# A change to a kernel

A Trainium2 kernel in raw Bass. Each change is traced through the code before it is run; then its result is given, and at the end why.

## The inputs

From the reference program:

~~~python
kernel_name = 'mk_adj_ffn_d1_adj_256_fb2ed0'
~~~

The reference program's inputs, by name, type and shape:

~~~text
x: float32 [64, 256, 256]
adj: float32 [64, 256, 256]
L0_gnn_epsilon: float32 []
L0_gnn_W1: float32 [256, 1024]
L0_gnn_b1: float32 [1024]
L0_gnn_rms_weight: float32 [1024]
L0_gnn_W2: float32 [1024, 256]
L0_gnn_b2: float32 [256]
L0_ffn_Wt: float32 [1024, 256]
L0_ffn_bt: float32 [1024]
L0_ffn_sl_cvx: float32 [1024, 8]
L0_ffn_of_cvx: float32 [1024, 8]
L0_ffn_sl_ccv: float32 [1024, 8]
L0_ffn_of_ccv: float32 [1024, 8]
L0_ffn_alpha: float32 [1024]
L0_ffn_Wc: float32 [256, 1024]
L0_ffn_bc: float32 [1024]
L0_ffn_Wg: float32 [256, 1024]
L0_ffn_bg: float32 [1024]
L0_ffn_Wd: float32 [1024, 256]
L0_ffn_bd: float32 [256]
~~~

## The kernel

This version passes the check below. Parts that the changes do not touch are left out, as marked.

~~~python
from contextlib import ExitStack
import concourse.bass as bass
from concourse import mybir
P = 128
F32 = mybir.dt.float32
BF16 = mybir.dt.bfloat16
ALU = mybir.AluOpType
ACT = mybir.ActivationFunctionType
ds = bass.ds
LN_EPS = 1e-5
RMS_EPS = 1e-6
UNIT = 16
PARTS = 3
HALF = 64
PAD = 32
SEL = PARTS * UNIT
ROWS = SEL + PARTS
BIG = 3.4028234663852886e38
A_WIDE, V_WIDE = 972, 990
A_COUNT, V_COUNT = 6, 9
BANK = 512
def steps(eng, n, body):
    body(0, 0, 0)
    body(1, 0, 1)
    if n > 4:
        with eng.Fori(1, n // 2 - 1) as h:
            body(h * 2, h, 0)
            body(h * 2 + 1, h, 1)
    body(n - 2, n // 2 - 1, 0)
    body(n - 1, n // 2 - 1, 1)
def steps_late(eng, n, body):
    for i in range(4):
        body(i, i // 2, i % 2)
    with eng.Fori(2, n // 2 - 1) as h:
        body(h * 2, h, 0)
        body(h * 2 + 1, h, 1)
    body(n - 2, n // 2 - 1, 0)
    body(n - 1, n // 2 - 1, 1)
def early(i):
    return isinstance(i, int) and i < 2
GROUP = (8, 7, 1)
X_IN = 2 * 16
def part_of(u):
    return 0 if u < 8 else 1 if u < 15 else 2
def halves(width):
    return (0, 0, BANK), (HALF, BANK, width)
class Shared:
    def __init__(self, nc, ctx, io):
        self.nc, self.io = nc, io
        self.B, self.N, self.D = io["x"].shape
        self.F = io["L0_gnn_W1"].shape[1]
        self.T = self.B * self.N
        self.FT, self.DH = self.F // P, self.D // P
        self.NT = self.T // P
        self.NP = io["L0_ffn_sl_cvx"].shape[1]
        def sb(name, shape, dt=F32):
            return ctx.enter_context(nc.sbuf_tensor(name, shape, dt))
        def dram(name, shape, dt=F32):
            return nc.dram_tensor(name, shape, dt, kind="Internal").ap()
        T, D, F, FT, NT, NP = self.T, self.D, self.F, self.FT, self.NT, self.NP
        self.x1_d = dram("x1_scratch", [T, D])
        self.xT_d = dram("xT_scratch", [D, T])
        self.dxs_d = dram("dxs_scratch", [PARTS, D, T], BF16)
        self.dx_d = dram("dx_scratch", [D, T])
        self.ws_d = dram("ws_scratch", [PARTS, FT // 2 * D + UNIT, 2, P], BF16)
        self.wp_d = dram("wp_scratch", [PARTS, FT // 2 * (D // 2) + UNIT // 2, 2, P], BF16)
        self.t_d = dram("t_scratch", [F, A_WIDE + T + V_WIDE])
        self.ident = sb("ident", [P, P])
        self.b1, self.rw, self.bc, self.bg, self.bt, self.al = (
            sb(n, [P, FT]) for n in ("b1", "rw", "bc", "bg", "bt", "al"))
        self.eps = sb("eps", [P, 1])
        self.coef = sb("coef", [P, 4, FT, NP])
        self.b2, self.bd = sb("b2", [P, D]), sb("bd", [P, D])
    def hold_weights(self, ctx):
        self.wt = ctx.enter_context(self.nc.sbuf_tensor("wt", [P, self.FT, self.D + 1], F32))
        self.cut = ctx.enter_context(self.nc.sbuf_tensor("cut", [P, self.FT, self.D // 2], F32))
        self.ax, self.vx = (ctx.enter_context(self.nc.sbuf_tensor(n, [P, self.D // UNIT, BANK], BF16))
                            for n in ("ax", "vx"))
        self.awt = ctx.enter_context(self.nc.sbuf_tensor("awt", [P, 2, UNIT, 2, P], BF16))
        self.vwt = ctx.enter_context(self.nc.sbuf_tensor("vwt", [P, 2, UNIT // 2, 2, P], BF16))
        self.ax_in, self.vx_in = ([ctx.enter_context(self.nc.semaphore(f"t_{n}_in{k}")) for k in range(3)]
# ... lines 82 to 103 left out
def newton_rsqrt(dve, sh, n, var, root, done, at):
    y, z = sh
    dve.reciprocal(y, root).then_inc(done, 1)
    dve.wait_ge(done, at + 1)
    dve.tensor_tensor(z, y, y, ALU.mult).then_inc(done, 1)
    dve.wait_ge(done, at + 2)
    dve.tensor_tensor(z, z, var, ALU.mult).then_inc(done, 1)
    dve.wait_ge(done, at + 3)
    dve.tensor_scalar(z, z, -0.5, 1.5, ALU.mult, ALU.add).then_inc(done, 1)
    dve.wait_ge(done, at + 4)
    dve.tensor_tensor(n, y, z, ALU.mult).then_inc(done, 1)
    dve.wait_ge(done, at + 5)
    return at + 5
def stage_prepare(s):
    nc, io = s.nc, s.io
    D, F, FT, DH = s.D, s.F, s.FT, s.DH
    with ExitStack() as ctx:
        def sb(name, shape, dt=F32):
            return ctx.enter_context(nc.sbuf_tensor(name, shape, dt))
        def sem(name):
            return ctx.enter_context(nc.semaphore(name))
# ... lines 125 to 138 left out
        with nc.Block() as block:
            @block.sync
            def _(sp):
# ... lines 142 to 148 left out
                for n, name in enumerate(("sl_cvx", "of_cvx", "sl_ccv", "of_ccv")):
                    sp.dma_start(s.coef[:, n], io[f"L0_ffn_{name}"].rearrange("(c p) n -> p c n", p=P)).then_inc(ld, 16)
# ... lines 151 to 177 left out
            def _(act):
                act.wait_ge(one_done, 1)
                for x in (s.vx, s.ax):
                    for p0 in (PAD, HALF + PAD):
                        act.activation(x[p0:p0 + PAD].rearrange("p a b -> p (a b)"),
                                       one[p0:p0 + PAD].to_broadcast([PAD, D // UNIT * BANK]), ACT.Identity)\
                            .then_inc(const_set, 1)
                act.wait_ge(turned, 1)
                act.activation(part[:, 0], psw[:], ACT.Identity).then_inc(part_done, 1)
                act.wait_ge(rest_done, 1)
                act.activation(part[:, 1], rest[:], ACT.Identity).then_inc(part_done, 1)
# ... lines 189 to 193 left out
            def _(dve):
# ... lines 195 to 200 left out
                for f in range(FT):
                    dve.tensor_scalar(s.wt[:, f, 0:D], s.wt[:, f, 0:D], s.bt[:, f:f + 1], None,
                                      ALU.add).then_inc(w_done, 1)
                dve.wait_ge(w_done, 1 + FT)
                dve.tensor_tensor(dwf[:, :, 0:D], s.wt[:, :, 0:D], s.wt[:, :, 1:D + 1], ALU.subtract)\
                    .then_inc(w_done, 1)
                dve.tensor_tensor(dwf[:, :, D:D + 1], s.wt[:, :, 0:1], s.wt[:, :, 1:2], ALU.subtract)\
                    .then_inc(w_done, 1)
                dve.tensor_tensor(dwf[:, :, D + 1:D + NQ - 1], s.wt[:, :, 1:D - 4:2], s.wt[:, :, 3:D - 2:2],
                                  ALU.subtract).then_inc(w_done, 1)
                dve.tensor_copy(dwf[:, :, D + NQ - 1:D + NQ], s.wt[:, :, D - 3:D - 2]).then_inc(w_done, 1)
                dve.tensor_tensor(s.cut[:, :, 0:NQ - 1], s.wt[:, :, 2:D:2], s.wt[:, :, 1:D - 1:2],
                                  ALU.subtract).then_inc(cut_done, 1)
                dve.tensor_copy(s.cut[:, :, NQ - 1:NQ], s.wt[:, :, D - 1:D]).then_inc(cut_done, 1)
                dve.wait_ge(part_done, 1)
                dve.tensor_tensor(rest[:], psw[:], part[:, 0], ALU.subtract).then_inc(rest_done, 1)
                dve.wait_ge(part_done, 2)
                dve.wait_ge(rest_done, 1)
                dve.tensor_tensor(part[:, 2], rest[:], part[:, 1], ALU.subtract).then_inc(part_done, 1)
                dve.wait_ge(sig_done, 2)
                for n in range(4):
                    for f in range(FT):
                        dve.tensor_scalar(s.coef[:, n, f], s.coef[:, n, f], sig[:, n // 2, f:f + 1], 0.5,
                                          ALU.mult, ALU.mult).then_inc(coef_done, 1)
                dve.tensor_scalar(s.bg[:], s.bg[:], 0.5, None, ALU.mult).then_inc(coef_done, 1)
def stage_gnn(s):
    nc, io = s.nc, s.io
    D, F, FT, DH, N = s.D, s.F, s.FT, s.DH, s.N
# ... lines 229 to 231 left out
    W = TT * P
    NI = s.T // W
    with ExitStack() as ctx:
        def sb(name, shape, dt=F32):
            return ctx.enter_context(nc.sbuf_tensor(name, shape, dt))
        def ps(name, shape):
            return ctx.enter_context(nc.psum_tensor(name, shape, F32))
        def sem(name):
            return ctx.enter_context(nc.semaphore(name))
# ... lines 241 to 307 left out
        with nc.Block() as block:
            @block.sync
            def _(sp):
# ... lines 311 to 322 left out
                def max_plus_loads(n):
                    sp.wait_ge(n_out, N_OUT * 4)
                    begin = s.T - V_WIDE
                    if n == 0:
                        s.load_vwt(sp, 0)
                        s.load_awt(sp, 0)
                        s.load_first(sp, s.vx, (0, 8), begin, V_WIDE, s.vx_in)
                    elif n == 1:
                        s.load_first(sp, s.vx, (8, 15), begin, V_WIDE, s.vx_in)
                    elif n == 2:
                        s.load_first(sp, s.ax, (0, 8), 0, A_WIDE, s.ax_in)
                    else:
                        s.load_first(sp, s.ax, (8, 15), 0, A_WIDE, s.ax_in)
# ... lines 336 to 387 left out
            def _(pool):
                pool.memset(ones[:], 1.0).then_inc(ones_done, 1)
                b2 = s.b2[:].unsqueeze(1).to_broadcast([P, TT, D])
                def step(i, hh, par):
                    for f in range(1, FT):
                        pool.wait_ge(sq_done, i * FT + f + 1)
                        if f == 1:
                            if not is0(i):
                                pool.wait_ge(ss_ready, i)
                            pool.tensor_tensor(sqa[:], sq[:, 0], sq[:, 1], ALU.add).then_inc(sqa_done, 2)
                        else:
                            pool.wait_ge(sqa_done, i * FT + f)
                            pool.tensor_tensor(sqa[:], sqa[:], sq[:, f % 2], ALU.add).then_inc(sqa_done, 1)
# ... lines 401 to 405 left out
                    pool.tensor_tensor(xb[:, par], xin[:, par], b2, ALU.add).then_inc(xb_done, 1)
                def differences(j):
# ... lines 408 to 410 left out
                    pool.tensor_tensor(ndx[:].rearrange(by_tile, d=D), nxn[:, :, 0:D], nxn[:, :, 1:D + 1], ALU.subtract)\
# ... lines 412 to 516 left out
            def _(act):
                def sides(i, par):
                    for g in range(G):
# ... lines 520 to 524 left out
                        act.activation(flat_out[:, 1:3], flat_in[:, 1:3], ACT.Identity).then_inc(side_in, 1)
                def aggregates(i, par):
                    for g in range(G):
# ... lines 528 to 530 left out
                        act.activation(agg[:, :, g * N:(g + 1) * N], ps_a[:, g], ACT.Identity)\
# ... lines 532 to 538 left out
                def turned_x(j):
# ... lines 540 to 542 left out
                    act.activation(nxT[:].rearrange("p c w -> p (c w)"), ps_n, ACT.Identity).then_inc(xT_done, 1)
                def turned_dx(j):
                    act.wait_ge(turned, j * 2 + 2)
                    act.activation(ndx[:], ps_n, ACT.Identity).then_inc(dxT_done, 1)
                    act.activation(part[:, 0], ps_n, ACT.Identity).then_inc(hi_done, 1)
                def middle(j):
                    act.wait_ge(rest_done, j + 1)
                    act.activation(part[:, 1].rearrange(by_tile, d=D), rest, ACT.Identity).then_inc(mid_done, 1)
# ... lines 551 to 590 left out
            def _(dve):
                def x_stats(i, hh, par, k):
# ... lines 593 to 596 left out
                    elif k == TT:
# ... lines 598 to 603 left out
                    else:
                        dve.wait_ge(xst_done, i * XST + 2 * TT)
                        dve.tensor_scalar(xvar[:], xaggr[:, :, 1], LN_EPS, None, ALU.add).then_inc(xst_done, 1)
                def normalise(i, hh, par):
# ... lines 608 to 613 left out
                    for t in range(TT):
                        dve.tensor_scalar(xn[:, t], xin[:, par, t], xaggr[:, t, 0:1], xrs[:, t:t + 1],
                                          ALU.subtract, ALU.mult)\
                            .then_inc(xn_done, 1)
                def diagonals(i, par):
                    for g in range(G):
# ... lines 620 to 624 left out
                        dve.scalar_tensor_tensor(flat_out[:, 0:4:3], s.ident[:].unsqueeze(1).to_broadcast([P, 2, P]),
                                                 s.eps[:], flat_in[:, 0:4:3], ALU.mult, ALU.add)\
# ... lines 627 to 634 left out
                def finish(i, hh, par, k):
                    if k == 0:
# ... lines 637 to 639 left out
                        dve.tensor_tensor(x1[:, par], ps_y[:], xb[:, par], ALU.add).then_inc(x1_done, 1)
                    elif k <= TT:
# ... lines 642 to 644 left out
                    elif k == TT + 1:
# ... lines 646 to 649 left out
                    else:
                        dve.wait_ge(stat_done, i * (2 * TT + 1) + 2 * TT + 1)
                        dve.tensor_scalar(nvar[:], aggr[:, :, 1], LN_EPS, None, ALU.add).then_inc(stat_done, 1)
# ... lines 653 to 657 left out
                def norm_tile(j, par, t):
# ... lines 659 to 661 left out
                    dve.tensor_scalar(nxn[:, t, 0:D], x1[:, par, t], aggr[:, t, 0:1], nrs[:, t:t + 1],
                                      ALU.subtract, ALU.mult).then_inc(nxn_done, 1)
                def remainder(j):
                    dve.wait_ge(hi_done, j + 1)
                    dve.tensor_tensor(rest, ps_n.rearrange(by_tile, d=D), part[:, 0].rearrange(by_tile, d=D),
                                      ALU.subtract).then_inc(rest_done, 1)
                def lowest(j):
                    dve.wait_ge(mid_done, j + 1)
                    dve.wait_ge(rest_done, j + 1)
                    dve.tensor_tensor(part[:, 2].rearrange(by_tile, d=D), rest, part[:, 1].rearrange(by_tile, d=D),
                                      ALU.subtract).then_inc(lo_done, 1)
                def step(i, hh, par):
                    last = isinstance(i, int) and i == NI - 1
                    for f in range(FT):
# ... lines 676 to 678 left out
                        dve.tensor_scalar(h[:, par, f], ps_h[:, f % 2], s.b1[:, f:f + 1], None, ALU.add)\
# ... lines 680 to 693 left out
                    dve.tensor_scalar(var[:], ps_ss, 1.0 / F, RMS_EPS, ALU.mult, ALU.add).then_inc(rs_done, 1)
# ... lines 695 to 704 left out
                    for m in range(2):
                        dve.tensor_tensor(h[:, par, m * half:(m + 1) * half], h[:, par, m * half:(m + 1) * half],
                                          rb, ALU.mult).then_inc(v_done, 1)
                    if late(i):
                        lowest(i - 3)
                assert FT > FINISH and FT == TT + 4 and 2 * W >= max(A_WIDE, V_WIDE)
# ... lines 711 to 729 left out
def stage_tropical(s):
    nc, io = s.nc, s.io
    D, F, FT, T = s.D, s.F, s.FT, s.T
    NU = D // UNIT
    AW, VW = A_WIDE, V_WIDE
# ... lines 735 to 745 left out
    with ExitStack() as ctx:
        def sb(name, shape, dt=F32):
            return ctx.enter_context(nc.sbuf_tensor(name, shape, dt))
        def sem(name):
            return ctx.enter_context(nc.semaphore(name))
# ... lines 751 to 767 left out
        with nc.Block() as block:
            @block.sync
            def _(sp):
# ... lines 771 to 785 left out
                def store_v(b, vpair, n):
                    for g in range(2):
                        f0 = (vpair * 2 + g) * P
                        sp.wait_ge(v_maxed, n + (2 * XR - 1 + g))
                        sp.dma_start(s.t_d[f0:f0 + P, ds(v_begin(b) + A_WIDE, VW)], vout[g][:]).then_inc(v_out[g], 16)
                def store_a(a, pair, n):
                    for g in range(2):
                        f0 = (pair * 2 + g) * P
                        sp.wait_ge(a_relued, n + (g + 1))
                        sp.dma_start(s.t_d[f0:f0 + P, ds(a * AW + A_WIDE, AW)], aout[g][:]).then_inc(a_out[g], 16)
                def unit(c, i, k):
# ... lines 797 to 807 left out
                    elif kk == 2:
# ... lines 809 to 816 left out
                    elif kk == 0:
                        load_ax(a1, au - 1)
                    elif kk == 2:
# ... lines 820 to 839 left out
            def _(pool):
# ... lines 841 to 847 left out
                for half in range(2):
                    moves, maxes = half * PAIRS * D, half * GF * (D - 1)
                    def move(d, pair):
# ... lines 851 to 860 left out
                        pool.tensor_tensor(grun[:, f:f + 2], old, src, ALU.add).then_inc(g_moved, 1)
# ... lines 862 to 883 left out
                    for f in range(GF):
                        f0 = (half * GF + f) * P
                        pool.wait_ge(g_moved, moves + D * PAIRS)
                        pool.dma_start(s.t_d[f0:f0 + P, NA * AW + A_WIDE:NA * AW + A_WIDE + GW], grun[:, f])\
# ... lines 888 to 891 left out
            def _(pe):
                def span(i):
# ... lines 894 to 897 left out
                    def products(chain, weights, x, width, first, done):
# ... lines 899 to 901 left out
                        mm.then_inc(done, 1)
# ... lines 903 to 927 left out
                        v_pass(3 * t + 1)
                        a_pass(4 * t + 3)
                        v_pass(3 * t + 2)
                with nc.Fori(0, NC * SPANS, engines=(mybir.EngineType.PE,), hint_back_edge=True) as i:
                    span(i)
            @block.scalar
            def _(act):
                act.sem_inc(a_relued, 2)
                def unit(r, u):
                    n = act.snap(r * PASSES + u * (2 * UNIT))
                    last = isinstance(u, int)
                    for j in range(UNIT):
                        for g in range(2):
                            act.wait_ge(a_summed, n + (2 * j + g + 1))
                            if last and j == UNIT - 1:
                                act.wait_ge(a_out[g], r * 16 + 16)
                                act.activation(aout[g][:], achain[g][:, 0:AW], ACT.Identity).then_inc(a_relued, 1)
                            else:
                                act.activation(achain[g][:, 0:AW], achain[g][:, 0:AW], ACT.Relu).then_inc(a_relued, 1)
                with act.Fori(0, NA * 4) as r:
                    with act.Fori(0, NU - 1) as u:
                        unit(r, u)
                    unit(r, NU - 1)
            @block.vector
            def _(dve):
                for x in (*aout, *vout):
                    dve.memset(x[:], 0.0).then_inc(room_clear, 1)
                dve.sem_inc(v_maxed, 2 * XR)
                def rows(c, p, k, last):
                    n = dve.snap(c * (2 * NQ) + k * (2 * XR))
                    seen = dve.snap(c * (NQ // XR * 16) + k * 16 + 16)
                    for r in range(XR):
                        dve.wait_ge(row_in[r], seen)
                        for g in range(2):
                            dve.wait_ge(v_summed, n + (2 * r + g + 1))
                            cut = s.cut[:, ds(p * 2 + g, 1), ds(k * XR + r, 1)].rearrange("p a b -> p (a b)")
                            chain = vchain[g][:, 0:VW]
                            if last and r == XR - 1:
                                dve.wait_ge(v_out[g], c * 16 + 16)
                                ins = dve.scalar_tensor_tensor(vout[g][:], row[:, r], cut, chain, ALU.add, ALU.max)
                            else:
                                ins = dve.scalar_tensor_tensor(chain, row[:, r], cut, chain, ALU.max, ALU.max)
                            ins.then_inc(v_maxed, 1)
                with dve.Fori(0, NV) as b:
                    with dve.Fori(0, 4) as p:
                        c = b * 4 + p
                        with dve.Fori(0, NQ // XR - 1) as k:
                            rows(c, p, k, False)
                        rows(c, p, NQ // XR - 1, True)
def stage_ffn(s):
    nc, io = s.nc, s.io
    D, F, FT, DH, NP = s.D, s.F, s.FT, s.DH, s.NP
    TT = 8
    W = TT * P
    NI = s.T // W
    TR = 4
    GR = 4
    OT = 2
    OQ = TT // OT
# ... lines 987 to 994 stand in the diff
    FIRST = {name: ENDS + k + 1 for k, name in enumerate(x for x in ORDER if x[:4] != "end_")}
    USED = ("x_pair", "c_pair", "c_merge2", "x_6", "c_4", "c_5", "x_7", "c_6", "c_7")
    PIECES = len(USED)
    AR = 6
    DOWN_SLOTS = FT - 1
    DOWN = -(-TT * FT // DOWN_SLOTS)
    TAKE = {-(-(q + 1) * OT * FT // DOWN): q for q in range(OQ)}
    assert (NP, FT % GR, FT % TR, X0 + 3) == (8, 0, 0, NP)
    with ExitStack() as ctx:
        def sb(name, shape, dt=F32):
            return ctx.enter_context(nc.sbuf_tensor(name, shape, dt))
        def ps(name, shape):
            return ctx.enter_context(nc.psum_tensor(name, shape, F32))
        def sem(name):
            return ctx.enter_context(nc.semaphore(name))
# ... lines 1010 to 1016 stand in the diff
        t = sb("f_t", [P, TR, W])
        cl = sb("f_cl", [P, 2, FT, W])
        gate = sb("f_gate", [P, GR, W])
        cvx, ccv = sb("f_cvx", [P, 2, W]), sb("f_ccv", [P, 2, W])
        piece = sb("f_piece", [P, AR, W])
        ps_h = ps("f_ps_h", [P, 2, W])
        ps_o = ps("f_ps_o", [P, 2, OT, D])
        chain = ps("f_chain", [P, W])
        ld_w, ld_wc, ld_wd, tables_done, diag_done = sem("f_ld_w"), sem("f_ld_wc"), sem("f_ld_wd"), sem("f_tables"), sem("f_diag_s")
        ld_xT = [sem("f_ldxT0"), sem("f_ldxT1")]
        ld_x1 = sem("f_ldx1")
        ld_t = [sem(f"f_ldt{r}") for r in range(TR)]
        h_ready, h_read, chain_fresh = sem("f_h_ready"), sem("f_h_read"), sem("f_chain_fresh")
        piece_done, relued, chained, alu_done = sem("f_piece_s"), sem("f_relued"), sem("f_chained"), sem("f_alu")
# ... lines 1031 to 1036 stand in the diff
        ov = io["out"].rearrange("b n d -> (b n) d").rearrange("(n p) d -> p n d", p=P)
        xTv = s.xT_d.rearrange("(c p) t -> p c t", p=P)
        AHEAD = 1
        def is0(i):
            return isinstance(i, int) and i == 0
        def is_last(i):
            return isinstance(i, int) and i == NI - 1
        def gelu_read(i, f):
            return i * (2 * FT) + (2 * f + 2)
        def done(i, f, name):
            return (i * FT + f) * DV + (FIRST if is0(i) and f == 0 else POS)[name]
        def done_before(i, f, name):
            return done(i, f - 1, name) if f > 0 else done(i - 1, FT - 1, name)
        with nc.Block() as block:
            @block.sync
            def _(sp):
                def load_xT(i, h, par):
                    if not early(i):
                        sp.wait_ge(h_ready, (i - 1) * (2 * FT))
                    sp.dma_start(xT[:, par], xTv[:, :, ds(i * W, W)]).then_inc(ld_xT[par], 16)
                def load_x1(i):
                    if not is0(i):
                        sp.wait_ge(out, i * 16)
                    sp.dma_start(x1[:], x1v[:, ds(i * TT, TT), :]).then_inc(ld_x1, 16)
                def store(i):
                    sp.wait_ge(o_done, (i + 1) * OQ)
                    sp.dma_start(ov[:, ds(i * TT, TT), :], x1[:]).then_inc(out, 16)
                def load_t(i, f):
                    sp.dma_start(t[:, f % TR], s.t_d[f * P:(f + 1) * P, ds(i * W + A_WIDE, W)]).then_inc(ld_t[f % TR], 16)
                load_t(0, 0)
                load_xT(0, 0, 0)
                sp.dma_start(wg[:], io["L0_ffn_Wg"].rearrange("(c p) f -> p c f", p=P)).then_inc(ld_w, 16)
                sp.dma_start(wc[:], io["L0_ffn_Wc"].rearrange("(c p) f -> p c f", p=P)).then_inc(ld_wc, 16)
                def step(i, h, par):
                    for f in range(FT):
                        if not (is0(i) and f < TR):
                            sp.wait_ge(alu_done, (i * FT + f - TR + 1) * DV)
                        if not (is0(i) and f == 0):
                            load_t(i, f)
                        if f == 0 and not is_last(i):
                            load_xT(i + 1, h + par, 1 - par)
                        if f == 0 and is0(i):
                            sp.dma_start(wd[:], io["L0_ffn_Wd"].rearrange("(c p) d -> p c d", p=P)).then_inc(ld_wd, 16)
                        if f == 2 and not early(i):
                            store(i - 2)
                        if f == 3 and not is0(i):
                            load_x1(i - 1)
                steps(sp, NI, step)
                store(NI - 2)
                load_x1(NI - 1)
                for q in range(OQ):
                    sp.wait_ge(o_done, (NI - 1) * OQ + (q + 1))
                    sp.dma_start(ov[:, (NI - 1) * TT + q * OT:(NI - 1) * TT + (q + 1) * OT], x1[:, q * OT:(q + 1) * OT])\
                        .then_inc(out, 16)
# ... lines 1091 to 1097 stand in the diff
                        pool.tensor_scalar(diag[:, f, m], s.ident[:], slope, None, ALU.mult).then_inc(diag_done, 1)
                def add_last(i, f):
                    if f < FT - 1:
                        pool.wait_ge(alu_done, done(i, f + 1, "end_mul"))
                    else:
                        pool.wait_ge(alu_done, done(i + 1, 0, "end_mul"))
                    pool.dma_start(cl[:, i % 2, f], gate[:, f % GR], accum_op=ALU.add).then_inc(added[i % 2][f % 2], 16)
                def add_bias(i):
# ... lines 1106 to 1113 stand in the diff
                            break
                        pool.wait_ge(alu_done, done(i, f, "c_7"))
                        pool.dma_start(cvx[:, f % 2], ccv[:, f % 2], accum_op=ALU.add).then_inc(summed[f % 2], 16)
                        if f == 1 and i > 0:
                            add_bias(i - 1)
                add_bias(NI - 1)
            @block.tensor
            def _(pe):
                NB = W // BANK
                def product(n, w, f, par, slot, banks=range(NB), fresh=False):
                    if not fresh and banks[0] == 0 and not (isinstance(n, int) and n < 2):
                        pe.wait_ge(h_read, n - 1)
                    for b in banks:
                        for c in range(DH):
                            mm = pe.matmul(ps_h[:, slot, b * BANK:(b + 1) * BANK], w[:, c, f * P:(f + 1) * P],
                                           xT[:, par, c, b * BANK:(b + 1) * BANK], start=(c == 0), stop=(c == DH - 1))
                    if banks[-1] == NB - 1:
                        mm.then_inc(h_ready, 1)
                def product_ahead(i, f, par, k, banks=range(NB)):
                    ahead = f + k
                    if is_last(i) and ahead >= FT:
                        return
                    product(i * (2 * FT) + (AHEAD + 2 * f + k), wc if k == 0 else wg, ahead % FT,
                            par if ahead < FT else 1 - par, 1 - k, banks)
                def link(i, f, m):
                    if is0(i):
                        pe.wait_ge(diag_done, f * CHAIN + m + 1)
                    pe.wait_ge(relued, i * (FT * CHAIN) + (f * CHAIN + m + 1))
                    for b in range(W // BANK):
                        mm = pe.matmul(chain[:, b * BANK:(b + 1) * BANK], diag[:, f, m],
                                       t[:, f % TR, b * BANK:(b + 1) * BANK], start=False, stop=True,
                                       skip_group_check=True)
                    mm.then_inc(chained, 1)
                def down(i, par, part, before):
                    if part == 0:
                        for k in range(2):
                            pe.wait_ge(added[par][k], before * ADDS)
                    for j in range(part * DOWN, min((part + 1) * DOWN, TT * FT)):
                        k, f = j // FT, j % FT
                        q = k // OT
                        if k % OT == 0 and f == 0 and not (is0(i) and q < 2):
                            pe.wait_ge(o_done, i * OQ + (q - 1))
                        mm = pe.matmul(ps_o[:, q % 2, k % OT], cl[:, par, f, k * P:(k + 1) * P], wd[:, f],
                                       start=(f == 0), stop=(f == FT - 1))
                        if k % OT == OT - 1 and f == FT - 1:
                            mm.then_inc(o_ready, 1)
                def step(i, h, par):
                    for f in range(FT):
                        if f == FT - 1 and not is_last(i):
                            pe.wait_ge(ld_xT[1 - par], (h + par) * 16 + 16)
                        link(i, f, 0)
                        if is0(i) and f == 0:
                            pe.wait_ge(ld_wc, 16)
                        product_ahead(i, f, par, 0, range(NB // 2))
                        link(i, f, 1)
                        product_ahead(i, f, par, 0, range(NB // 2, NB))
                        link(i, f, 2)
                        product_ahead(i, f, par, 1)
                        if not is0(i) and 1 <= f <= DOWN_SLOTS:
                            down(i - 1, 1 - par, f - 1, h + par)
                pe.wait_ge(ld_t[0], 16)
                for b in range(NB):
                    mm = pe.matmul(chain[:, b * BANK:(b + 1) * BANK], s.ident[:], t[:, 0, b * BANK:(b + 1) * BANK],
                                   start=True, stop=True)
                mm.then_inc(chain_fresh, 1)
                pe.wait_ge(ld_xT[0], 16)
                pe.wait_ge(ld_w, 16)
                product(0, wg, 0, 0, 0, fresh=True)
                def last_down(fs):
                    for f in fs:
                        for k in range(TT):
                            to = ps_h[:, k // 4, k % 4 * D:(k % 4 + 1) * D]
                            mm = pe.matmul(to, cl[:, 1, f, k * P:(k + 1) * P], wd[:, f], start=(f == 0 and k % 2 == 0),
                                           stop=(f == FT - 1), skip_group_check=True)
                            if k % OT == OT - 1 and f == FT - 1:
                                mm.then_inc(o_ready, 1)
                pe.wait_ge(ld_wd, 16)
                steps(pe, NI, step)
                pe.wait_ge(h_read, NI * (2 * FT))
                tiles = NI // 2 - 1
                pe.wait_ge(added[1][0], tiles * ADDS + 3 * 16)
                pe.wait_ge(added[1][1], tiles * ADDS + 3 * 16)
                last_down(range(FT - 2))
                pe.wait_ge(added[1][0], tiles * ADDS + 4 * 16)
                last_down(range(FT - 2, FT - 1))
                pe.wait_ge(last_done, 4)
                last_down(range(FT - 1, FT))
            @block.scalar
            def _(act):
                def gate_of(f, slot):
                    act.activation(gate[:, f % GR], ps_h[:, slot], ACT.Tanh, bias=s.bg[:, f:f + 1], scale=0.5)\
                        .then_inc(h_read, 1)
                def gelu_of(f, par, slot):
                    act.activation(cl[:, par, f], ps_h[:, slot], ACT.Gelu, bias=s.bc[:, f:f + 1]).then_inc(h_read, 1)
                def product_ahead(i, f, h, par, k):
                    ahead = f + k
                    if is_last(i) and ahead >= FT:
                        return
                    act.wait_ge(h_ready, i * (2 * FT) + (AHEAD + 2 * f + k + 1))
                    if k == 0:
                        if f == 0 and not early(i):
                            act.wait_ge(o_ready, (i - 1) * OQ)
                        gelu_of(f, par, 1)
                    else:
                        if f >= 3:
                            act.wait_ge(added[par][(f - 3) % 2], h * ADDS + (f - 3) // 2 * 16 + 16)
                        elif not is0(i):
                            act.wait_ge(added[1 - par][(f - 3) % 2], (h - 1 + par) * ADDS + (f - 3 + FT) // 2 * 16 + 16)
                        gate_of(ahead % FT, 0)
                def begin(i, f):
                    act.wait_ge(ld_t[f % TR], i * (FT // TR * 16) + (f // TR * 16 + 16))
                    if is0(i) and f == 0:
                        act.wait_ge(chain_fresh, 1)
                    else:
                        act.wait_ge(alu_done, done_before(i, f, "x_chain"))
                    act.activation(chain[:], t[:, f % TR], ACT.Relu, bias=dif[:, 1, f, 0:1],
                                   scale=dif[:, 0, f, 0:1]).then_inc(relued, 1)
                def step(i, h, par):
                    for f in range(FT):
# ... lines 1233 to 1239 stand in the diff
                                act.wait_ge(alu_done, done_before(i, f, USED[before]))
                        def relu(k, side, p):
# ... lines 1242 to 1257 stand in the diff
                            gate_of(0, 0)
                        link(1)
                        relu(2, 1, C1 - 1)
                        line(3, 0, 6)
                        link(2)
                        line(4, 1, 4)
                        product_ahead(i, f, h, par, 0)
                        line(5, 1, 5)
                        line(6, 0, 7)
                        line(7, 1, 6)
                        if f < FT - 1:
                            begin(i, f + 1)
                        elif not is_last(i):
# ... lines 1271 to 1277 stand in the diff
            def _(dve):
                coef = s.coef
                dve.tensor_tensor(dif[:, 0:2], coef[:, 0:2, :, 0:NP - 1], coef[:, 0:2, :, 1:NP], ALU.subtract)\
                    .then_inc(tables_done, 1)
# ... lines 1282 to 1288 stand in the diff
                        dve.wait_ge(summed[f % 2], h * (2 * ADDS) + par * ADDS + f // 2 * 16 + 16)
                        dve.wait_ge(h_read, gelu_read(i, f))
                        dve.scalar_tensor_tensor(x, g, -0.5, x, ALU.mult, ALU.add).then_inc(alu_done, 1)
                    else:
                        dve.wait_ge(alu_done, done(i, f + 1, "end_sub") if f < FT - 1 else done(i + 1, 0, "end_sub"))
                        g = gate[:, f % GR]
                        dve.scalar_tensor_tensor(g, g, 1.0, x, ALU.add, ALU.mult).then_inc(alu_done, 1)
                def step(i, h, par):
                    for f in range(FT):
                        very_first = is0(i) and f == 0
                        ti, x = t[:, f % TR], cvx[:, f % 2]
                        def slope(side, p):
                            return coef[:, 2 * side, f, p:p + 1]
                        def offset(side, p):
                            return coef[:, 2 * side + 1, f, p:p + 1]
                        def take(k):
                            dve.wait_ge(piece_done, (i * FT + f) * PIECES + (k + 1))
                            return piece[:, k % AR]
                        def after(name):
                            dve.wait_ge(alu_done, done(i, f, name))
                        def end_before(k):
                            if f > 0:
                                end(i, f - 1, h, par, k)
# ... lines 1312 to 1318 stand in the diff
                        pair = take(2)
                        dve.scalar_tensor_tensor(pair, ti, slope(1, C1), pair, ALU.mult, ALU.subtract)\
                            .then_inc(alu_done, 1)
# ... lines 1322 to 1340 stand in the diff
                        dve.tensor_tensor(cs, cs, take(8), ALU.min).then_inc(alu_done, 1)
                        if not is0(i) and f in TAKE:
                            finish(i - 1, TAKE[f])
                def finish(i, q):
                    dve.wait_ge(o_ready, i * OQ + (q + 1))
                    if q == 0:
                        dve.wait_ge(bias_in, i * 16 + 16)
                    x = x1[:, q * OT:(q + 1) * OT]
                    dve.tensor_tensor(x, ps_o[:, q % 2], x, ALU.add).then_inc(o_done, 1)
                dve.sem_inc(alu_done, ENDS)
                steps(dve, NI, step)
                f = FT - 1
                x, g, c = cvx[:, f % 2], gate[:, f % GR], cl[:, 1, f]
                dve.wait_ge(alu_done, done(NI - 1, f, "c_7"))
                dve.tensor_tensor(x, x, ccv[:, f % 2], ALU.add).then_inc(last_done, 1)
                dve.wait_ge(last_done, 1)
                dve.wait_ge(h_read, gelu_read(NI - 1, f))
                dve.scalar_tensor_tensor(x, c, -0.5, x, ALU.mult, ALU.add).then_inc(last_done, 1)
                dve.wait_ge(last_done, 2)
                dve.scalar_tensor_tensor(g, g, 1.0, x, ALU.add, ALU.mult).then_inc(last_done, 1)
                dve.wait_ge(last_done, 3)
                dve.tensor_tensor(c, c, g, ALU.add).then_inc(last_done, 1)
                for q in range(OQ):
                    dve.wait_ge(o_ready, (NI - 1) * OQ + (q + 1))
                    if q == 0:
                        dve.wait_ge(bias_in, NI * 16)
                    x = x1[:, q * OT:(q + 1) * OT]
                    y = ps_h[:, q // 2, q % 2 * BANK:(q % 2 + 1) * BANK].rearrange("p (k d) -> p k d", k=OT)
                    dve.tensor_tensor(x, y, x, ALU.add).then_inc(o_done, 1)
def build(nc, io):
    with ExitStack() as ctx:
        s = Shared(nc, ctx, io)
        with ExitStack() as held:
            s.hold_weights(held)
            stage_prepare(s)
            stage_gnn(s)
            stage_tropical(s)
        stage_ffn(s)
def kernel(**inputs):
    import ml_dtypes
    import numpy as np
    import concourse.bacc as bacc
    from concourse.bass_utils import run_bass_kernel_spmd
    arrays = {name: np.ascontiguousarray(a) for name, a in inputs.items()}
    for name, a in arrays.items():
        if a.ndim == 0:
            arrays[name] = a.reshape(1)
    arrays["ident"] = np.eye(P, dtype=np.float32)
    arrays["sel"] = np.ascontiguousarray(np.broadcast_to(
        np.tile(np.eye(UNIT), (PARTS, 1))[:, :, None], (SEL, UNIT, P))).astype(ml_dtypes.bfloat16)
    nc = bacc.Bacc("TRN2", target_bir_lowering=False, num_devices=1)
    io = {name: nc.dram_tensor(f"in_{name}", a.shape, mybir.dt.from_np(a.dtype), kind="ExternalInput").ap()
          for name, a in arrays.items()}
    io["out"] = nc.dram_tensor("out_x", arrays["x"].shape, F32, kind="ExternalOutput").ap()
    build(nc, io)
    r = run_bass_kernel_spmd(nc, [{f"in_{name}": a for name, a in arrays.items()}], core_ids=[0])
    return r.results[0]["out_x"]
~~~

## The check

Each version is built for the chip and then run in the instruction-level simulator with its race detector on. The run must end, and the outputs must be finite and agree with the reference within bounds. A version can fail by a data race, a semaphore race, a deadlock, NaN or inf, wrong values, a read of memory that it has not written, or a refusal by the build. The simulator fills memory that was never written with NaN and refuses most reads of bytes that still belong to an earlier tile.

## Change 1, to the kernel above

~~~diff
--- before.py
+++ after.py
@@ -987,8 +987,8 @@
     CHAIN = 3
     X0 = 5
     C0, C1 = 1, 3
-    ORDER = ("x_pair", "c_pair", "c_pair2", "c_merge2", "x_6", "c_4", "x_chain", "end_sub", "c_5", "end_mul",
-             "x_7", "c_6", "c_7")
+    ORDER = ("x_pair", "c_pair", "c_pair2", "c_merge2", "c_4", "x_6", "x_chain", "c_5", "end_sub", "x_7",
+             "end_mul", "c_6", "c_7")
     DV = len(ORDER)
     ENDS = 2
     POS = {name: k + 1 for k, name in enumerate(ORDER)}
@@ -1010,7 +1010,7 @@
         wc, wg = sb("f_wc", [P, DH, F]), sb("f_wg", [P, DH, F])
         wd = sb("f_wd", [P, FT, D])
         dif = sb("f_dif", [P, 4, FT, NP - 1])
-        rel = sb("f_rel", [P, FT])
+        rel, knee = sb("f_rel", [P, FT]), sb("f_knee", [P, FT])
         diag = sb("f_diag", [P, FT, CHAIN, P])
         xT = sb("f_xT", [P, 2, DH, W])
         x1 = sb("f_x1", [P, TT, D])
@@ -1031,6 +1031,7 @@
         o_ready, o_done, out = sem("f_o_ready"), sem("f_o_done"), sem("f_out")
         added = [[sem(f"f_added{par}{k}") for k in range(2)] for par in range(2)]
         summed = [sem(f"f_summed{k}") for k in range(2)]
+        paired = [sem(f"f_paired{k}") for k in range(2)]
         ADDS = FT // 2 * 16
         bias_in, last_done = sem("f_bias_in"), sem("f_last")
         x1v = s.x1_d.rearrange("(n p) d -> p n d", p=P)
@@ -1091,7 +1092,7 @@
                 sp.wait_ge(out, (NI - 1) * 16 + OQ * 16)
             @block.gpsimd
             def _(pool):
-                pool.wait_ge(tables_done, 3)
+                pool.wait_ge(tables_done, 4)
                 for f in range(FT):
                     for m in range(CHAIN):
                         slope = dif[:, 0, f, m + 1:m + 2] if m < CHAIN - 1 else s.coef[:, 0, f, CHAIN:CHAIN + 1]
@@ -1106,8 +1107,13 @@
                     pool.wait_ge(ld_x1, i * 16 + 16)
                     pool.dma_start(x1[:], s.bd[:].unsqueeze(1).to_broadcast([P, TT, D]), accum_op=ALU.add)\
                         .then_inc(bias_in, 16)
+                def add_pair(i, f):
+                    pool.wait_ge(piece_done, (i * FT + f) * PIECES + 1)
+                    pool.wait_ge(alu_done, done(i, f, "x_pair"))
+                    pool.dma_start(cvx[:, f % 2], piece[:, 0], accum_op=ALU.add).then_inc(paired[f % 2], 16)
                 for i in range(NI):
                     for f in range(FT):
+                        add_pair(i, f)
                         if i > 0 or f > 0:
                             add_last(i - (f == 0), (f - 1) % FT)
                         if i == NI - 1 and f == FT - 1:
@@ -1233,7 +1239,9 @@
                         n = i * FT + f
                         ti = t[:, f % TR]
                         def room(k):
-                            if k >= AR:
+                            if k == AR:
+                                act.wait_ge(paired[f % 2], h * (2 * ADDS) + par * ADDS + f // 2 * 16 + 16)
+                            elif k > AR:
                                 act.wait_ge(alu_done, done(i, f, USED[k - AR]))
                             elif not (is0(i) and f == 0):
                                 before = max(j for j in range(PIECES) if j % AR == k % AR)
@@ -1242,16 +1250,17 @@
                             room(k)
                             act.activation(piece[:, k % AR], ti, ACT.Relu, bias=dif[:, 2 * side + 1, f, p:p + 1],
                                            scale=dif[:, 2 * side, f, p:p + 1]).then_inc(piece_done, 1)
-                        def line(k, side, p):
+                        def line(k, side, p, offset=None):
                             room(k)
-                            act.activation(piece[:, k % AR], ti, ACT.Identity, bias=s.coef[:, 2 * side + 1, f, p:p + 1],
+                            o = p if offset is None else offset
+                            act.activation(piece[:, k % AR], ti, ACT.Identity, bias=s.coef[:, 2 * side + 1, f, o:o + 1],
                                            scale=s.coef[:, 2 * side, f, p:p + 1]).then_inc(piece_done, 1)
                         def link(m):
                             act.wait_ge(chained, n * CHAIN + m)
                             act.activation(chain[:], chain[:], ACT.Relu, bias=dif[:, 1, f, m:m + 1])\
                                 .then_inc(relued, 1)
                         first = is0(i) and f == 0
-                        relu(0, 0, X0 - 1)
+                        line(0, 0, X0, X0 - 1)
                         relu(1, 1, C0 - 1)
                         if first:
                             act.wait_ge(h_ready, 1)
@@ -1271,7 +1280,7 @@
                             begin(i + 1, 0)
                         product_ahead(i, f, h, par, 1)
                         line(8, 1, 7)
-                act.wait_ge(tables_done, 3)
+                act.wait_ge(tables_done, 4)
                 begin(0, 0)
                 steps(act, NI, step)
             @block.vector
@@ -1282,7 +1291,8 @@
                 dve.tensor_tensor(dif[:, 2:4], coef[:, 2:4, :, 1:NP], coef[:, 2:4, :, 0:NP - 1], ALU.subtract)\
                     .then_inc(tables_done, 1)
                 dve.tensor_tensor(rel[:], coef[:, 3, :, C1], coef[:, 3, :, C0], ALU.subtract).then_inc(tables_done, 1)
-                dve.wait_ge(tables_done, 3)
+                dve.tensor_tensor(knee[:], coef[:, 1, :, X0], coef[:, 1, :, X0 - 1], ALU.subtract).then_inc(tables_done, 1)
+                dve.wait_ge(tables_done, 4)
                 def end(i, f, h, par, k):
                     x, g = cvx[:, f % 2], cl[:, par, f]
                     if k == 0:
@@ -1312,7 +1322,7 @@
                             elif not is0(i):
                                 end(i - 1, FT - 1, h - 1 + par, 1 - par, k)
                         xs, cs = x, ccv[:, f % 2]
-                        dve.scalar_tensor_tensor(xs, ti, slope(0, X0), take(0), ALU.mult, ALU.add)\
+                        dve.tensor_scalar(xs, ti, dif[:, 0, f, X0 - 1:X0], knee[:, f:f + 1], ALU.mult, ALU.max)\
                             .then_inc(alu_done, 1)
                         dve.scalar_tensor_tensor(cs, ti, slope(1, C0), take(1), ALU.mult, ALU.subtract)\
                             .then_inc(alu_done, 1)
@@ -1322,19 +1332,20 @@
                         after("c_pair2")
                         dve.scalar_tensor_tensor(cs, pair, rel[:, f:f + 1], cs, ALU.add, ALU.min)\
                             .then_inc(alu_done, 1)
-                        dve.scalar_tensor_tensor(xs, xs, offset(0, X0), take(3), ALU.add, ALU.max).then_inc(alu_done, 1)
                         after("c_merge2")
                         dve.scalar_tensor_tensor(cs, cs, offset(1, C0), take(4), ALU.add, ALU.min).then_inc(alu_done, 1)
+                        dve.wait_ge(paired[f % 2], h * (2 * ADDS) + par * ADDS + f // 2 * 16 + 16)
+                        dve.tensor_tensor(xs, xs, take(3), ALU.max).then_inc(alu_done, 1)
                         after("x_6")
                         dve.wait_ge(chained, (i * FT + f + 1) * CHAIN)
                         dve.scalar_tensor_tensor(xs, chain[:], offset(0, CHAIN), xs, ALU.add, ALU.max)\
                             .then_inc(alu_done, 1)
-                        end_before(0)
                         after("c_4")
                         dve.tensor_tensor(cs, cs, take(5), ALU.min).then_inc(alu_done, 1)
-                        end_before(1)
+                        end_before(0)
                         after("x_chain")
                         dve.tensor_tensor(xs, xs, take(6), ALU.max).then_inc(alu_done, 1)
+                        end_before(1)
                         after("c_5")
                         dve.tensor_tensor(cs, cs, take(7), ALU.min).then_inc(alu_done, 1)
                         after("c_6")
~~~

### Trace

1. The diff, in order.
- ORDER is rearranged; it still has 13 names, so DV = 13.
- A new SBUF tile `knee` [P, FT] is added.
- A new semaphore pair `paired[0..1]` is added.
- The pool's `tables_done` wait goes from 3 to 4.
- A new `add_pair(i, f)` on the pool is a DMA that adds `piece[:, 0]` into `cvx[:, f % 2]`.
- ACT `room(6)` now waits on `paired`.
- `line` gains an offset argument, and piece 0 becomes `line(0, 0, X0, X0 - 1)`.
- ACT's `tables_done` wait goes from 3 to 4.
- DVE adds the `knee` subtraction and waits for 4.
- DVE `x_pair` becomes a `tensor_scalar` on `ti` with no `take(0)`.
- `x_6` moves behind `c_4`, and `end_sub` and `end_mul` move.

2. Does the emission order match ORDER? The new positions are x_pair 1, c_pair 2, c_pair2 3, c_merge2 4, c_4 5, x_6 6, x_chain 7, c_5 8, end_sub 9, x_7 10, end_mul 11, c_6 12, c_7 13. DVE emits x_pair, c_pair, pair, merge2, c_4, x_6, x_chain, c_5, end_before(0), x_7, end_before(1), c_6, c_7. They agree. Step (0,0) has no ends: FIRST gives x_pair 3, c_4 7, x_6 8, x_chain 9, c_5 10, x_7 11, c_7 13. The initial `sem_inc(alu_done, ENDS)` supplies 2, and 11 instructions bring it to 13.

3. Do the values agree? `dif[:, 0, f, 4]` = s4 - s5, and `knee` = o5 - o4. x_pair gives max((s4 - s5)t, o5 - o4). Piece 0 is s5·t + o4. The sum is max(s4·t + o4, s5·t + o5), the old value after its offset. `x_6` then needs only the max with piece 3. The arithmetic closes.

4. Table readiness. Increments of `tables_done` are two for `dif`, one for `rel` and one for `knee`, hence 4. Pool, ACT and DVE all wait for 4 before using the tables. `knee` is written before its first read. It costs FT·4 bytes per partition, a small growth.

5. Do the `paired` counts agree? Each step adds FT/2 DMAs of 16 per parity, which is ADDS. With i = 2h + par, `h * (2 * ADDS) + par * ADDS + f // 2 * 16 + 16` equals the count through (i, f). At (0,0) the value is 16; at (0,2) it is 32; at (1,0) it is ADDS + 16. A second DMA of one parity needs x_pair(f+2), which DVE issues after x_6(f) has waited for the full earlier count, so no two are in flight on one semaphore.

6. Piece slot 0. ACT writes it as piece 0, and the DMA reads it after `piece_done >= (i*FT+f)*9 + 1`. Piece 6 overwrites it only after `paired` is full. The next step's piece 0 waits for `x_7`, the user of piece 6. Slots 1 and 2 are freed by c_pair and c_merge2 for pieces 7 and 8. Slots 3, 4 and 5 wait in the next step for x_6, c_4 and c_5. Every slot has its guard.

7. cvx. The DMA waits for x_pair, and x_6 waits for the DMA. The Trainium skill says in its DMA page that the full completion increment means the data has landed, so x_6 reads the sum. The older same-parity `summed` DMA was waited for by end_sub in step f-1, before x_pair(f). The end_mul read of cvx is at count 11, covered by the wait for c_6 (12) before c_7. These accesses are ordered.

8. Could the pool queue deadlock? Its order is add_pair(i,f), add_last of f-1, the c_7 wait, the summed DMA, and at f = 1 add_bias(i-1). add_last needs end_mul of step f, which needs x_6(f), whose pair DMA is already issued. add_bias(i-1) waits for ld_x1, loaded by SP at step i, f = 3. With TR = 4 that needs alu_done i·FT·13, reached when step i-1 ends, and store(i-2), whose `o_done` value (i-1)·OQ comes from finishes inside step i-1. DVE blocked at x_6(i,2) does not stop either. ACT room(6) needs piece 0, x_pair and what stands before the pair DMA in the pool queue. No cycle appears.

9. The removed wait. The old x_pair had `take(0)`, meaning `piece_done >= (i*FT+f)*PIECES + 1`. ACT produces that piece after `begin(i, f)`, which waits for `ld_t[f % TR]`. So `take(0)` also ordered DVE's own read of `ti` behind the t load. The new line is `dve.tensor_scalar(xs, ti, dif[:, 0, f, X0 - 1:X0], knee[:, f:f + 1], ALU.mult, ALU.max)`. It reads `t[:, f % TR]` with no wait directly before it. What orders it?

10. Middle trip, step (i, f) with f > 0: the previous step's c_7 uses `take(8)`. ACT issues `line(8, 1, 7)` after `begin(i, f + 1)`, so piece 8 of step f-1 implies that the load for step f had landed. At f = 0 with i > 0, `begin(i + 1, 0)` stands in the same place. DVE waits for piece 8 before it reaches the next x_pair, so later trips are covered, the last step included.

11. First trip, (0,0): there is no previous piece 8. Preceding DVE work is the four table subtractions, `dve.wait_ge(tables_done, 4)` and `dve.sem_inc(alu_done, ENDS)`. `tables_done` is raised only by DVE itself. `very_first` is computed, but the printed lines from it to x_pair contain no wait; `end_before` is only defined there, and `take`, `after` are not called. The t slot is filled by `load_t(0, 0)` on SP, which raises `ld_t[0]`. Only PE and ACT wait for that semaphore. Nothing orders the DMA's write of `t[:, 0]` against DVE's read. The following c_pair does call `take(1)`, too late for x_pair.

12. Timing does not help. DVE does four small subtractions, while the DMA carries a [P, W] fp32 tile of 512 KiB at W = 1024. The Trainium skill gives a fixed cost of about 2 µs per DMA plus transfer time, so the read would likely see old bytes. Even a lucky schedule leaves the pair unordered for a race detector.

13. Weighing: tables, counts, slots, cvx and the pool queue close. The one open access is DVE's read of `t[:, 0]` at step (0,0), unordered with the load on every schedule. Stale or unwritten bytes would be consequences of the same missing order. The expected first report is a data race between the SP load of t and the first x_pair.

Verdict before the run: it fails with a data race (chance of passing: 4 in 100).

### Result

The version read memory that it had not written, or went out of bounds.

~~~text
RuntimeError: Attempt to read data for sbuf tensor f_t (id: 77) accessed memory that's potentially conflicting with
  - vwt (line 80, 
~~~

## Trying a fix

Step 11 found this fault. The message names `f_t`, whose bytes at that read still conflict with the earlier tensor `vwt`, declared on line 80; the rest is cut. The first x_pair reads `t[:, 0]` before `load_t(0, 0)` lands, and needs DVE's own wait on `ld_t[0]`.

~~~diff
--- before.py
+++ after.py
@@ -1323,4 +1323,6 @@
                                 end(i - 1, FT - 1, h - 1 + par, 1 - par, k)
                         xs, cs = x, ccv[:, f % 2]
+                        if very_first:
+                            dve.wait_ge(ld_t[0], 16)
                         dve.tensor_scalar(xs, ti, dif[:, 0, f, X0 - 1:X0], knee[:, f:f + 1], ALU.mult, ALU.max)\
                             .then_inc(alu_done, 1)
~~~

The count 16 is the full increment of `load_t(0, 0)`, so the first read follows the landed data. The next load on `ld_t[0]` waits for `alu_done` 13, behind this wait, so no uncounted increment races it. Later x_pairs stay covered by `take(8)`. The load waits for nothing on DVE, so no deadlock arises. What remains is a second fault in the `paired` accumulation or the rearranged counts, hidden by the early stop; the recount found none. Chance of passing: 90 in 100.

The patched version passed the check.

The run confirms the added order in the simulator; the patched version was not run on a chip. The patch cures the fault: at (0,0) DVE waits for the full load before it reads. It takes back no part of the change. The cause says x_pair "needs DVE's own wait on `ld_t[0]`", but that wait is not the only possible one: a wait for `piece_done` at 1 before x_pair would also order the read, through ACT's `begin(0, 0)`.

## Why change 1 failed

The rule that decides is that data has landed only once the full completion increment has arrived; it comes from the Trainium skill's DMA page. Before the change, `take(0)` in x_pair carried that order: it waited for `piece_done`, which ACT raises after `begin(0, 0)` has seen the full count. A chip could be harmed too, though not run: DVE can read leftover bytes, and `cvx` for the first step could carry them to the output.

The trace in hindsight. Steps 9 to 11 found the cause. Step 13 went wrong: "The expected first report is a data race between the SP load of t and the first x_pair." It assumed that the unordered pair would be reported before the read itself was refused. The verdict repeats that error in the kind of failure, though a failure was rightly expected.

The printed code pointed the other way. The `with ExitStack() as held` block closes before `stage_ffn(s)`, so `f_t` may reuse space of `wt`, `awt`, `vwt` and the rest. Step 11 had already found that nothing orders the DMA's write of `t[:, 0]` against DVE's read, so the read can come before the write. The check refuses most reads of bytes that still belong to an earlier tile, and that refusal arises at the read. Step 12 stopped at "old bytes" without asking whose they were. Recounted, the 13 positions, the 11 instructions of the first step, and the `paired` and slot guards stand, and the patched version passed with all of them unchanged.

To carry over. When an operand that came through a semaphore wait is dropped from an instruction, check what else that wait ordered, at the first trip above all. If the unguarded read can come ahead of the load of a tile that lies over an earlier tile's bytes, the report may be the refusal of that read and not a race.
